# A change to a kernel

A Trainium2 kernel in raw Bass. Each change is traced through the code before it is run; then its result is given, and at the end why.

## The inputs

The reference program's inputs, by name, type and shape:

~~~text
x: float32 [32, 64, 256]
ctx_1024: float32 [32, 64, 128]
fside_BxSx2_0: float32 [32, 64, 2]
L0_xattn_Wq: float32 [256, 256]
L0_xattn_Wkv: float32 [128, 512]
L0_xattn_Wout: float32 [256, 256]
L0_xattn_bout: float32 [256]
L0_ffn_gamma: float32 [256]
L0_ffn_beta: float32 [256]
L0_ffn_mu: float32 [256, 16, 128]
L0_ffn_scale: float32 [1]
L0_ffn_W1: float32 [16, 256, 64]
L0_ffn_b1: float32 [16, 64]
L0_ffn_W2: float32 [16, 64, 256]
L0_ffn_b2: float32 [16, 256]
~~~

## The kernel

This version passes the check below. Parts that the changes do not touch are left out, as marked.

~~~python
import concourse.bass as bass
from concourse import mybir
from contextlib import ExitStack
F32 = mybir.dt.float32
F32R = mybir.dt.float32r
ALU = mybir.AluOpType
ACT = mybir.ActivationFunctionType
AX = mybir.AxisListType
P = 128
BATCH, SEQ, DIM, CDIM = 32, 64, 256, 128
TILES = BATCH * SEQ // P
KD = DIM // P
HEADS, HD = 32, 8
EXPERTS, SLOTS, HID = 16, 128, 64
ES = EXPERTS * SLOTS
AHEAD = 4
BANK = 512
LN_EPS = 1e-5
L2_EPS = 1e-12
ROPE_FREQ = (1.0, 0.01)
SAFE = 80.0
GROUPS = 4
HC = HID + 1
VC = HD + 1
VBUF = 3
NQ = 4
LATE = 5
def wait(eng, sem, value):
    if isinstance(value, int) and value <= 0:
        return
    eng.wait_ge(sem, value)
def build(nc, x, ctx_in, pos, Wq, Wkv, Wout, bout, gamma, beta, mu, scale, W1, b1, W2, b2, out):
    ctx = ExitStack()
    with ctx:
        def sb(name, *shape, dt=F32):
            return ctx.enter_context(nc.sbuf_tensor(name, list(shape), dt))
        def split(name, *shape):
            return sb(name + "_h", *shape, dt=F32R), sb(name + "_l", *shape, dt=F32R)
        def sem(name):
            return ctx.enter_context(nc.semaphore(name))
        ident = sb("ident", P, P)
        ones = sb("ones", P, P)
        wqkv = split("wqkv", P, KD + 2, DIM)
        wo = sb("wo", P, KD, DIM)
        mu_raw = sb("mu_raw", P, KD, ES)
        mun = split("mun", P, KD, ES)
        w12_raw = sb("w12_raw", P, 2, ES)
        w1 = split("w1", P, KD, EXPERTS * HID)
        w2 = split("w2", P, EXPERTS // 2, DIM)
        mu_r = sb("mu_r", P, 5, EXPERTS)
        b2s = sb("b2s", 96, DIM)
        b2w = sb("b2w", 96, DIM, dt=F32R)
        boutb = sb("boutb", P, DIM)
        scaleb = sb("scaleb", P, 1)
        nshift = sb("nshift", P, 1)
# ... lines 56 to 59 left out
        sinb = sb("sinb", P, TILES, 8)
        mhalf = sb("mhalf", P, TILES)
        threehalf = sb("threehalf", P, TILES)
        hmask = sb("hmask", P, 4)
        warm = sb("warm", P, 1)
        hmask_g = sb("hmask_g", P, 16)
        xa = sb("xa", P, TILES, DIM)
        ctile = sb("ctile", P, 8, CDIM)
        st1 = sb("st1", P, TILES, 6)
        ln1 = sb("ln1", P, 8, TILES)
        xl = sb("xl", P, 2, DIM)
        xn = sb("xn", P, 2, DIM)
        xT = split("xT", P, 2, 3, P)
        ra = sb("ra", P, 64, 8)
        rb = sb("rb", P, 64, 8)
        qkr = sb("qkr", P, 2, DIM)
        qT = sb("qT", P, 2, P)
        kT = sb("kT", P, 2, 4, P)
        vw = sb("vw", P, VBUF, 2, HEADS // 2, 2 * VC)
        mx = sb("mx", P, GROUPS, 8)
        pb = sb("pb", P, 2, GROUPS, 8, SEQ)
        pT = sb("pT", P, 16, P)
        rc = sb("rc", P, HEADS)
        on = sb("on", P, DIM)
        oT = sb("oT", P, DIM)
# ... lines 85 to 88 left out
        rn = sb("rn", P, 2)
        xlT = split("xlT", P, KD, P)
        eb = sb("eb", P, EXPERTS, SLOTS)
        es = sb("es", P, EXPERTS)
        es3 = sb("es3", P, 96)
        rs = sb("rs", P, 2, 2)
        rh = sb("rh", P, EXPERTS, 2)
        gT = split("gT", P, EXPERTS // 2, P)
        esT = sb("esT", 96, P, dt=F32R)
        bank = [ctx.enter_context(nc.psum_tensor(f"bank{i}", [P, BANK], F32)) for i in range(8)]
        x_loaded = [sem("x_loaded0"), sem("x_loaded1")]
        wqkv_loaded = sem("wqkv_loaded")
        small_loaded = sem("small_loaded")
        wo_loaded = sem("wo_loaded")
# ... lines 103 to 114 left out
        rope_ready = sem("rope_ready")
        musq_ready = sem("musq_ready")
        muss_ready = sem("muss_ready")
        muss_clamped = sem("muss_clamped")
        mur_step = sem("mur_step")
        mur_ready = sem("mur_ready")
        rb_filled = sem("rb_filled")
        rb_ready = sem("rb_ready")
        muscale_step = sem("muscale_step")
        split_step = sem("split_step")
        w12_ready = sem("w12_ready")
        mu_ready = sem("mu_ready")
        wqkv_step = sem("wqkv_step")
        wqkv_ready = sem("wqkv_ready")
        shift_step = sem("shift_step")
        shift_ready = sem("shift_ready")
        st1_ready = sem("st1_ready")
        var1_step = sem("var1_step")
        var1_ready = sem("var1_ready")
        r1_step = sem("r1_step")
        r1_ready = sem("r1_ready")
        xn_ready = sem("xn_ready")
        xb_ready = sem("xb_ready")
        xT_filled = sem("xT_filled")
        xT_split = sem("xT_split")
        xT_ready = sem("xT_ready")
        qk_filled = sem("qk_filled")
        v_filled = sem("v_filled")
        ropeab_done = sem("ropeab_done")
        qk_roped = sem("qk_roped")
        v_ready = sem("v_ready")
        q_filled = sem("q_filled")
        k_filled = sem("k_filled")
        q_ready = sem("q_ready")
        k0_ready = sem("k0_ready")
        k1_ready = sem("k1_ready")
        hmask_step = sem("hmask_step")
# ... lines 152 to 210 left out
        out_d = out.rearrange("b s d -> (b s) d").rearrange("(t p) d -> p t d", p=P)
        def row(v, n):
            return v.rearrange("(a d) -> a d", a=1).broadcast_to([P, n])
        PER = BANK // (2 * HC)
        HG = [range(i, min(i + PER, EXPERTS)) for i in range(0, EXPERTS, PER)]
        GG = [(HG[i][0], HG[min(i + 1, len(HG) - 1)][-1] + 1) for i in range(0, len(HG), 2)]
        LB0 = (0, 1, 2, 5)
        HB = (4, 5, 0, 1, 2, 3)
        GB = (6, 4)
        NT = 16
        def flat(t):
            return (t if isinstance(t, bass.AP) else t[:]).rearrange("p a b -> p (a b)")
        wqkv_raw = flat(pT)[:, 0:(KD + 2) * DIM].rearrange("p (k n) -> p k n", n=DIM)
        w1_raw, w2_raw = w12_raw[:, 0, :], w12_raw[:, 1, :]
        musq = [flat(eb), w12_raw[:, 0, :]]
        mu_rb = flat(eb)
        eblk = flat(pT).rearrange("p (m e j) -> p m e j", m=4, j=32)
        eT = mu_raw[:, 0, :].rearrange("p (a e j) -> p a e j", a=4, j=32)
        b1b = mu_raw[:, 1, 0:EXPERTS * HID].rearrange("p (e h) -> p e h", h=HID)
        gammab = mu_raw[:, 1, 1024:1024 + DIM]
        betab = mu_raw[:, 1, 1024 + DIM:1024 + 2 * DIM]
        w12f = flat(w12_raw)
        XW = EXPERTS * 2 * HC
        xw = w12f[:, 0:XW].rearrange("p (e c) -> p e c", c=2 * HC)
        yo = w12f[:, XW:XW + 2 * DIM].rearrange("p (a d) -> p a d", d=DIM)
# ... lines 236 to 239 left out
        def _(sp):
            def load_ctx(i, t0, t1):
                wait(sp, xT_filled, t1 - 8)
                sp.dma_start(ctile[:, t0 % 8:t0 % 8 + t1 - t0, :], ctx_d[:, t0:t1, :]).then_inc(ctx_loaded[i], 16)
            def turn_blocks(t):
                sp.wait_ge(eblk_ready, t * 4 + 4)
                wait(sp, g_filled, t * 2)
                for a in range(4):
                    for m in range(4):
                        sp.dma_start(eT[32 * m:32 * m + 32, a], eblk[32 * a:32 * a + 32, m]).then_inc(eT_loaded, 16)
            def store(t, p):
                sp.wait_ge(yo_ready, t + 1)
                sp.dma_start(out_d[:, t, :], yo[:, p, :]).then_inc(stored[p], 16)
            sp.dma_start(xa[:, 0:AHEAD, :], x_d[:, 0:AHEAD, :]).then_inc(x_loaded[0], 16)
            load_ctx(0, 0, 8)
            sp.dma_start(posb[:], pos_d).then_inc(pos_loaded, 16)
            sp.dma_start(wqkv_raw[:, 0:KD, :], Wq.rearrange("(k p) n -> p k n", p=P)).then_inc(wqkv_loaded, 16)
            sp.dma_start(wqkv_raw[:, KD:KD + 2, :], Wkv.rearrange("p (k n) -> p k n", k=2)).then_inc(wqkv_loaded, 16)
            sp.dma_start(xa[:, AHEAD:TILES, :], x_d[:, AHEAD:TILES, :]).then_inc(x_loaded[1], 16)
            sp.dma_start(scaleb[:], row(scale, 1)).then_inc(small_loaded, 16)
            sp.dma_start(boutb[:], row(bout, DIM)).then_inc(bout_loaded, 16)
            for k in range(KD):
                sp.dma_start(w1_raw[:, k * 1024:(k + 1) * 1024].rearrange("p (e h) -> p e h", h=HID),
                             W1[:, k * P:(k + 1) * P, :].rearrange("e p h -> p e h")).then_inc(w12_loaded, 16)
            sp.dma_start(w2_raw.rearrange("p (k d) -> p k d", d=DIM),
                         W2.rearrange("e h d -> (e h) d").rearrange("(k p) d -> p k d", p=P)).then_inc(w12_loaded, 16)
            sp.dma_start(wo[:], Wout.rearrange("(k p) n -> p k n", p=P)).then_inc(wo_loaded, 16)
            sp.dma_start(mu_raw[:], mu.rearrange("(k p) e s -> p k (e s)", p=P)).then_inc(mu_loaded, 16)
            load_ctx(1, 8, 12)
            load_ctx(2, 12, 16)
            sp.wait_ge(mu_ready, NQ * KD)
            sp.dma_start(b1b.rearrange("p e h -> p (e h)"), row(b1.rearrange("e h -> (e h)"), EXPERTS * HID))\
                .then_inc(wb_loaded, 16)
            sp.wait_ge(b2_cleared, 2)
            for r in (0, 32, 64):
                sp.dma_start(b2s[r:r + EXPERTS, :], b2).then_inc(wb_loaded, 16)
            sp.dma_start(gammab, row(gamma, DIM)).then_inc(wb_loaded, 16)
            sp.dma_start(betab, row(beta, DIM)).then_inc(wb_loaded, 16)
            for t in range(TILES):
                turn_blocks(t)
                if t:
                    store(t - 1, (t - 1) % 2)
            store(TILES - 1, 1)
            for p in range(2):
                sp.wait_ge(stored[p], 16 * TILES // 2)
        @block.gpsimd
        def _(pool):
# ... lines 287 to 309 left out
            def norm_x(t):
                wait(pool, xT_filled, t - 1)
                g.tensor_scalar(xn[:, t % 2, :], xa[:, t, :], ln1[:, 4, t].unsqueeze(1), ln1[:, 6, t].unsqueeze(1),
                                ALU.subtract, ALU.mult).then_inc(xn_ready, 1)
            def add_bout(t):
                g.tensor_tensor(xa[:, t, :], xa[:, t, :], boutb[:], ALU.add).then_inc(xb_ready, 1)
            def rope_sums(t):
                pool.wait_ge(ropeab_done, t * 2 + 2)
                wait(pool, q_filled, t)
                for e in range(2):
                    g.tensor_tensor(qkr[:].rearrange("p a (n e) -> p (a n) e", e=2)[:, :, e],
                                    ra[:].rearrange("p h (c e) -> p (h c) e", e=2)[:, :, e],
                                    rb[:].rearrange("p h (c e) -> p (h c) e", e=2)[:, :, 1 - e],
                                    ALU.add).then_inc(qk_roped, 1)
            def deviations(L, t0, t1, step, base, done):
                rsqrt(L[:, 5, t0:t1], L[:, 6, t0:t1], (L[:, 1, t0:t1], L[:, 3, t0:t1], L[:, 7, t0:t1]), step, base)\
                    .then_inc(done, 1)
            def split_pool(raw, halves, base, done):
                high, low = halves
                g.tensor_copy(high, raw).then_inc(split_step, 1)
                pool.wait_ge(split_step, base + 1)
                g.tensor_tensor(low, raw, high.bitcast(F32), ALU.subtract).then_inc(done, 1)
            def split_w(j):
                raw, halves, c = (w1_raw, w1, j) if j < NQ else (w2_raw, w2, j - NQ)
                if j == 0:
                    pool.wait_ge(w12_loaded, 48)
                cols = slice(c * BANK, (c + 1) * BANK)
                split_pool(raw[:, cols], [flat(h)[:, cols] for h in halves], j, w12_ready)
            def square_mu(c):
                if c == 0:
                    pool.wait_ge(mu_loaded, 16)
                cols = slice(c * BANK, (c + 1) * BANK)
                for k in range(KD):
                    g.tensor_tensor(musq[k][:, cols], mu_raw[:, k, cols], mu_raw[:, k, cols], ALU.mult)\
                        .then_inc(musq_ready, 1)
                pool.wait_ge(musq_ready, c * 3 + 2)
                g.tensor_tensor(musq[0][:, cols], musq[0][:, cols], musq[1][:, cols], ALU.add).then_inc(musq_ready, 1)
            def mu_norms():
                pool.wait_ge(muss_clamped, NQ)
                R = [mu_r[:, i, :] for i in range(5)]
                rsqrt(R[0], R[1], (R[2], R[3], R[4]), mur_step, 0).then_inc(mur_ready, 1)
            def clear_xw():
                g.memset(w12f[:, 0:XW], 0.0).then_inc(xw_step, 1)
                pool.wait_ge(xw_step, 1)
                for b in range(2):
                    g.memset(xw[64 * b:64 * b + 64, :, b * HC + HID:b * HC + HC], 1.0).then_inc(xw_const, 1)
                pool.wait_ge(xw_const, 2)
            def scale_mu(c, k):
                if k == 0:
                    pool.wait_ge(rb_ready, c + 1)
                cols, n = slice(c * BANK, (c + 1) * BANK), c * KD + k
                g.tensor_tensor(mu_raw[:, k, cols], mu_raw[:, k, cols], mu_rb[:, cols], ALU.mult)\
                    .then_inc(muscale_step, 1)
                pool.wait_ge(muscale_step, n + 1)
                split_pool(mu_raw[:, k, cols], [h[:, k, cols] for h in mun], 2 * NQ + n, mu_ready)
            def step(s, *work):
                if s + 1 < TILES:
                    rope_sums(s + 1)
                if s + 3 < TILES:
                    norm_x(s + 3)
                    add_bout(s + 3)
                for what, at in work:
                    what(*at)
# ... lines 373 to 400 left out
            def affine(t, p):
                pool.wait_ge(z_ready, t + 1)
                g.tensor_tensor(xl[:, p, :], xl[:, p, :], gammab, ALU.mult).then_inc(aff_step, 1)
                pool.wait_ge(aff_step, t + 1)
                g.tensor_tensor(xl[:, p, :], xl[:, p, :], betab, ALU.add).then_inc(xl_ready, 1)
            def spread_sums(t):
                pool.wait_ge(es_ready, t + 1)
                wait(pool, esT_filled, t)
                g.tensor_tensor(es3[:].rearrange("p (r c) -> p r c", r=3)[:, :, 0:EXPERTS],
                                es[:].unsqueeze(1).broadcast_to([P, 3, EXPERTS]),
                                ones[:, 0:3 * EXPERTS].rearrange("p (r c) -> p r c", r=3), ALU.mult)                    .then_inc(es3_ready, 1)
            def row_scale(t, p):
                s = sm2[:, p, :]
                pool.wait_ge(ss_clamped, t + 1)
                rsqrt(s[:, 0:1], s[:, 3:4], (s[:, 1:2], s[:, 2:3], s[:, 4:5]), rn_step, t * 6).then_inc(rn_step, 1)
                pool.wait_ge(rn_step, t * 6 + 6)
                wait(pool, e_ready, (t - 1) * 4)
                g.tensor_tensor(rn[:, p:p + 1], s[:, 3:4], scaleb[:], ALU.mult).then_inc(rn_ready, 1)
# ... lines 419 to 424 left out
            pool.wait_ge(b2_split, 1)
            g.tensor_tensor(b2w[32:64, :], b2s[32:64, :], b2w[32:64, :].bitcast(F32), ALU.subtract).then_inc(b2_ready, 1)
            pool.wait_ge(b2_ready, 1)
            for t in range(2):
# ... lines 429 to 433 left out
                    deviations(ln2, TILES - LATE, TILES, r2_step, 5, r2_ready)
            with pool.Fori(1, TILES // 2 - 1) as i:
                for p in range(2):
                    spread_sums(i * 2 + p)
                    row_scale(i * 2 + p + 1, 1 - p)
                    affine(i * 2 + p + 2, p)
            spread_sums(TILES - 2)
            row_scale(TILES - 1, 1)
            spread_sums(TILES - 1)
        @block.scalar
        def _(act):
            a = nc.scalar
            act.wait_ge(wqkv_loaded, 32)
            a.copy(flat(wqkv[0]), flat(wqkv_raw)).then_inc(wqkv_step, 1)
            act.wait_ge(ang_ready, 1)
            a.activation(ang[:], ang[:], ACT.Sin).then_inc(sin_ready, 1)
            def exp_group(t, gr):
                act.wait_ge(sub_done, t * 4 + gr + 1)
                g = pb[:, t % 2, gr].rearrange("p h k -> p (h k)")
                a.activation(g, g, ACT.Exp, scale=HD ** -0.5).then_inc(p_ready, 1)
            def pT_copy(t, gr):
                act.wait_ge(pT_filled, t * 4 + gr + 1)
                if gr == 0:
                    wait(act, o_filled, t)
                a.copy(pT[:, 4 * gr:4 * gr + 4, :].rearrange("p a b -> p (a b)"), bank[6 + gr % 2][:])\
                    .then_inc(pT_ready, 1)
            def v_copy(t):
                act.wait_ge(v_filled, t + 1)
                wait(act, o_filled, t - VBUF + 1)
                for b in range(2):
                    for j in range(2):
                        src = bank[6][64 * b:64 * b + 64, 0:DIM].rearrange(
                            "p (n j d) -> p n j d", j=2, d=HD)[:, :, j, :]
                        a.copy(vw[64 * j:64 * j + 64, t % VBUF, b, :, j * VC:j * VC + HD], src).then_inc(v_ready, 1)
            def q_copy(t):
                act.wait_ge(q_filled, t + 1)
                wait(act, s_filled, t * 4)
                a.copy(qT[:], bank[6][:, DIM:2 * DIM].rearrange("p (j n) -> p j n", j=2)).then_inc(q_ready, 1)
            def k1_copy(t):
                for j in range(4):
                    a.activation(kT[:, 1, j, :], bank[5][:, 3 * P:4 * P], ACT.Copy, scale=hmask[:, j:j + 1])\
                        .then_inc(k1_ready, 1)
            def oT_copy(t, b=5):
                act.wait_ge(onT_filled, t + 1)
                a.copy(oT[:], bank[b][:, 0:DIM]).then_inc(oT_ready, 1)
            def xT_high(t):
                act.wait_ge(xT_filled, t + 1)
                a.copy(flat(xT[0][:, t % 2]), bank[7][:, 0:3 * P]).then_inc(xT_split, 1)
            def rb_copy(c):
                act.wait_ge(rb_filled, c + 1)
                a.copy(mu_rb[:, c * BANK:(c + 1) * BANK], bank[6][:]).then_inc(rb_ready, 1)
            def step(s, norms=None):
                if s >= 1:
                    pT_copy(s - 1, 3)
                if norms is not None:
                    rb_copy(norms)
                exp_group(s, 0)
                if s + 2 < TILES:
                    xT_high(s + 2)
                if s + 1 < TILES:
                    v_copy(s + 1)
                else:
                    act.wait_ge(w12_ready, 2 * NQ)
                    sumsq(0, 0)
                    xlT_high(0)
                exp_group(s, 1)
                if s + 1 < TILES:
                    q_copy(s + 1)
                    k1_copy(s + 1)
                pT_copy(s, 0)
                exp_group(s, 2)
                if s >= 1:
                    oT_copy(s - 1)
                pT_copy(s, 1)
                exp_group(s, 3)
                pT_copy(s, 2)
            def sumsq(t, p):
                act.wait_ge(xl_ready, t + 1)
                a.activation(sq, xl[:, p, :], ACT.Square, accum_out=ss[:, p:p + 1]).then_inc(ss_ready, 1)
            def slot_exps(t, p, chunks=range(4), banks=HB):
                if 0 in chunks:
                    act.wait_ge(rn_ready, t + 1)
                    wait(act, es_ready, t)
                for c in chunks:
                    act.wait_ge(l_filled, t * 4 + c + 1)
                    a.activation(eb[:, 4 * c:4 * c + 4, :].rearrange("p a b -> p (a b)"), bank[banks[c]][:], ACT.Exp,
                                 scale=rn[:, p:p + 1], bias=nshift[:]).then_inc(e_ready, 1)
            def xlT_high(t):
                act.wait_ge(xlT_filled, t + 1)
                a.copy(flat(xlT[0]), bank[6][:, 0:DIM]).then_inc(xlT_split, 1)
            def gelus(t):
                for i, (e0, e1) in enumerate(GG):
                    act.wait_ge(hn_ready, t * len(HG) + min(2 * i + 2, len(HG)))
                    a.activation(hb[:, e0:e1], hb[:, e0:e1], ACT.Gelu).then_inc(h_ready, 1)
            def gT_high(t):
                act.wait_ge(esT_filled, t + 1)
                a.copy(esT[:], bank[7][0:96, 0:P]).then_inc(esT_split, 1)
                for c in range(2):
                    act.wait_ge(g_filled, t * 2 + c + 1)
                    a.copy(gT[0][:, 4 * c:4 * c + 4, :].rearrange("p a b -> p (a b)"), bank[GB[c]][:])\
                        .then_inc(gT_split, 1)
            def ffn_step(s, p, last=False, sums=True):
                if not last:
                    xlT_high(s + 1)
                gelus(s)
                if not last:
                    slot_exps(s + 1, 1 - p)
                gT_high(s)
                if sums:
                    sumsq(s + 2, p)
            act.wait_ge(consts_dve, 3)
            xT_high(0)
            v_copy(0)
            xT_high(1)
            q_copy(0)
            act.wait_ge(hmask_step, 2)
            k1_copy(0)
            a.activation(warm[:], hmask[:, 0:1], ACT.Exp).then_inc(warmed, 1)
            for s in range(TILES):
                step(s, s - 8 if 8 <= s < 8 + NQ else None)
            act.wait_ge(shift_ready, 1)
            slot_exps(0, 0, (0, 1), LB0)
            pT_copy(TILES - 1, 3)
            slot_exps(0, 0, (2, 3), LB0)
            oT_copy(TILES - 1, 4)
            sumsq(1, 1)
            with act.Fori(0, TILES // 2 - 1) as i:
                for p in range(2):
                    ffn_step(i * 2 + p, p)
            ffn_step(TILES - 2, 0, sums=False)
            ffn_step(TILES - 1, 1, last=True, sums=False)
        @block.vector
        def _(dve):
# ... lines 567 to 572 left out
            def moments(st, L, t0, t1, var_scale, var_bias, step, base, done):
                L = [L[:, i, t0:t1] for i in range(8)]
                st = [st[:, t0:t1, i] for i in range(6)]
                v.tensor_tensor(L[0], st[1], st[4], ALU.add).then_inc(step, 1)
                v.tensor_tensor(L[1], st[1], st[4], ALU.subtract).then_inc(step, 1)
                v.tensor_tensor(L[2], st[2], st[5], ALU.add).then_inc(step, 1)
                dve.wait_ge(step, base + 3)
# ... lines 580 to 592 left out
            PI = 3.141592653589793
            PI32 = 3.1415925
            TURN_HI, ROUND = 6.28125, 12582912.0
            TURN_LO = 2 * PI - TURN_HI
# ... lines 597 to 602 left out
            v.tensor_scalar(turns[:], ang[:], 1 / (2 * PI), ROUND, ALU.mult, ALU.add).then_inc(ang_step, 1)
            dve.wait_ge(ang_step, 4)
            v.tensor_scalar(turns[:], turns[:], ROUND, None, ALU.subtract).then_inc(ang_step, 1)
            dve.wait_ge(ang_step, 5)
            af, tf = (z[:].rearrange("p a t c f -> p (a t c f)") for z in (ang, turns))
            v.scalar_tensor_tensor(out=af, in0=tf, scalar=-TURN_HI, in1=af, op0=ALU.mult, op1=ALU.add)\
                .then_inc(ang_step, 1)
            dve.wait_ge(ang_step, 6)
            v.scalar_tensor_tensor(out=af, in0=tf, scalar=-TURN_LO, in1=af, op0=ALU.mult, op1=ALU.add)\
                .then_inc(ang_step, 1)
            dve.wait_ge(ang_step, 7)
            v.tensor_scalar(af, af, PI32, -PI32, ALU.min, ALU.max).then_inc(ang_ready, 1)
            def xT_low(t):
                dve.wait_ge(xT_split, t + 1)
                v.tensor_tensor(flat(xT[1][:, t % 2]), bank[7][:, 0:3 * P], flat(xT[0][:, t % 2]).bitcast(F32), ALU.subtract)\
                    .then_inc(xT_ready, 1)
            def rope_products(t):
                dve.wait_ge(qk_filled, t + 1)
                src = bank[4][:].rearrange("p (h c) -> p h c", c=8)
                v.tensor_tensor(ra[:], src, cosb[:, t, :].unsqueeze(1).broadcast_to([P, 64, 8]), ALU.mult)\
                    .then_inc(ropeab_done, 1)
                v.tensor_tensor(rb[:], src, sinb[:, t, :].unsqueeze(1).broadcast_to([P, 64, 8]), ALU.mult)\
                    .then_inc(ropeab_done, 1)
            def k_copy(t):
                dve.wait_ge(k_filled, t + 1)
                v.tensor_tensor(kT[:, 0], bank[4][:, 3 * P:4 * P].unsqueeze(1).broadcast_to([P, 4, P]),
                                hmask[:].unsqueeze(2).broadcast_to([P, 4, P]), ALU.mult).then_inc(k0_ready, 1)
            def softmax_max(t, gr):
                dve.wait_ge(s_filled, t * 4 + gr + 1)
                v.reduce_max(mx[:, gr, :], bank[gr][:].rearrange("p (h k) -> p h k", k=SEQ), AX.X)\
                    .then_inc(max_done, 1)
            def softmax_sub(t, gr):
                dve.wait_ge(max_done, t * 4 + gr + 1)
                v.tensor_tensor(pb[:, t % 2, gr], bank[gr][:].rearrange("p (h k) -> p h k", k=SEQ),
                                mx[:, gr, :].unsqueeze(2).broadcast_to([P, 8, SEQ]), ALU.subtract)\
                    .then_inc(sub_done, 1)
            def normalise(t):
                dve.wait_ge(o_filled, t + 1)
                o = bank[4][:, 0:HEADS * VC].rearrange("p (h c) -> p h c", c=VC)
                v.reciprocal(rc[:], o[:, :, HD]).then_inc(rc_done, 1)
                dve.wait_ge(rc_done, t + 1)
                v.tensor_tensor(on[:].rearrange("p (h d) -> p h d", d=HD), o[:, :, 0:HD],
                                rc[:].unsqueeze(2).broadcast_to([P, HEADS, HD]), ALU.mult).then_inc(on_ready, 1)
            def residual(t, b=5):
                dve.wait_ge(a_filled, t + 1)
                dve.wait_ge(xb_ready, t + 1)
                v.tensor_tensor(xa[:, t, :], bank[b][:, 0:DIM], xa[:, t, :], ALU.add).then_inc(x1_ready, 1)
            def stats(t):
                dve.wait_ge(x1_ready, t + 1)
                v.bn_stats(st2[:, t, :], xa[:, t, :]).then_inc(st2_ready, 1)
            def mu_clamp(q):
                dve.wait_ge(muss_ready, q + 1)
                v.tensor_scalar(mu_r[:, 0, 4 * q:4 * q + 4], bank[7][:, 3 * P:3 * P + 4], L2_EPS * L2_EPS, None, ALU.max)\
                    .then_inc(muss_clamped, 1)
            def step(s, norms=None):
                if s + 1 < TILES:
                    rope_products(s + 1)
                softmax_max(s, 0)
                softmax_sub(s, 0)
                if s + 1 == TILES:
                    xlT_copy(0)
                    clamp(0, 0)
                softmax_max(s, 1)
                if s >= 2:
                    residual(s - 2)
                softmax_sub(s, 1)
                if s + 2 < TILES:
                    xT_low(s + 2)
                if norms is not None:
                    mu_clamp(norms)
                softmax_max(s, 2)
                softmax_sub(s, 2)
                if s >= 1:
                    normalise(s - 1)
                if s + 1 < TILES:
                    k_copy(s + 1)
                softmax_max(s, 3)
                softmax_sub(s, 3)
                if s >= 2:
                    stats(s - 2)
            def center(t, p):
                wait(dve, xlT_filled, t - 1)
                v.tensor_scalar(xl[:, p, :], xa[:, t, :], ln2[:, 4, t].unsqueeze(1), ln2[:, 6, t].unsqueeze(1),
                                ALU.subtract, ALU.mult).then_inc(z_ready, 1)
            def clamp(t, p):
                dve.wait_ge(ss_ready, t + 1)
                wait(dve, rn_ready, t - 1)
                v.tensor_scalar(sm2[:, p, 0:1], ss[:, p:p + 1], L2_EPS * L2_EPS, None, ALU.max)\
                    .then_inc(ss_clamped, 1)
            def xlT_copy(t):
                dve.wait_ge(xlT_split, t + 1)
                v.tensor_tensor(flat(xlT[1]), bank[6][:, 0:DIM], flat(xlT[0]).bitcast(F32), ALU.subtract)\
                    .then_inc(xlT_ready, 1)
            dve.wait_ge(wqkv_step, 1)
            v.tensor_tensor(flat(wqkv[1]), flat(wqkv_raw), flat(wqkv[0]).bitcast(F32), ALU.subtract)\
                .then_inc(wqkv_ready, 1)
            xT_low(0)
            dve.wait_ge(sin_ready, 1)
            for e in range(2):
                dst = cosb[:].rearrange("p t (c f e) -> p t c f e", c=2, f=2)[:, :, :, :, e]
                v.tensor_copy(dst.rearrange("p t c f -> p (t c) f"), ang[:, 0].rearrange("p t c f -> p (t c) f"))\
                    .then_inc(rope_ready, 1)
                dst = sinb[:].rearrange("p t (c f e) -> p t c f e", c=2, f=2)[:, :, :, :, e]
                v.tensor_scalar(dst.rearrange("p t c f -> p (t c) f"), ang[:, 1].rearrange("p t c f -> p (t c) f"),
                                1.0 - 2.0 * e, None, ALU.mult).then_inc(rope_ready, 1)
            dve.wait_ge(x_loaded[1], 16)
            for t in range(AHEAD, AHEAD + 6):
                v.bn_stats(st1[:, t, :], xa[:, t, :]).then_inc(st1_ready, 1)
            dve.wait_ge(rope_ready, 4)
            rope_products(0)
            xT_low(1)
            dve.wait_ge(consts_pool, 4)
            v.reduce_sum(hmask_g[:], ident[:].rearrange("p (n d) -> p n d", d=HD), AX.X).then_inc(hmask_step, 1)
            dve.wait_ge(hmask_step, 1)
            v.reduce_sum(hmask[:], hmask_g[:].rearrange("p (g j) -> p j g", j=4), AX.X).then_inc(hmask_step, 1)
            for t in range(AHEAD + 6, TILES):
                v.bn_stats(st1[:, t, :], xa[:, t, :]).then_inc(st1_ready, 1)
                if t == AHEAD + 8:
                    dve.wait_ge(hmask_step, 2)
                    k_copy(0)
            for s in range(TILES - 1):
                if s == 1:
                    dve.wait_ge(st1_ready, TILES)
# ... lines 726 to 742 left out
            def xw_copy(t, c):
                dve.wait_ge(xw_filled, t * 2 + c + 1)
                for b in range(2):
                    rows = slice(64 * b, 64 * b + 64)
                    v.tensor_tensor(xw[rows, 8 * c:8 * c + 8, b * HC:b * HC + HID],
                                    bank[2 + c][rows].rearrange("p (e h) -> p e h", h=HID),
                                    b1b[rows, 8 * c:8 * c + 8, :], ALU.add).then_inc(xw_ready, 1)
            def turn_e(t, c):
                dve.wait_ge(e_ready, t * 4 + c + 1)
                if c == 0:
                    wait(dve, eT_loaded, t * NT * 16)
                v.transpose(eblk[:, :, 4 * c:4 * c + 4, :].rearrange("p m e j -> p e m j"),
                            eb[:, 4 * c:4 * c + 4, :].rearrange("p e (m j) -> p e m j", j=32)).then_inc(eblk_ready, 1)
            def sum_e(t, c):
                if c == 0:
                    wait(dve, es3_ready, t)
                ins = v.reduce_sum(es[:, 4 * c:4 * c + 4], eb[:, 4 * c:4 * c + 4, :], AX.X)
                if c == 3:
                    ins.then_inc(es_ready, 1)
            def row_sum(t, p):
                dve.wait_ge(es_ready, t + 1)
                v.reduce_sum(rs[:, p, 0:1], es[:], AX.X).then_inc(rs_step, 1)
                dve.wait_ge(rs_step, t * 2 + 1)
                v.reciprocal(rs[:, p, 1:2], rs[:, p, 0:1]).then_inc(rs_step, 1)
# ... lines 767 to 776 left out
            def gT_low(t):
                for c in range(2):
                    high, low = (h[:, 4 * c:4 * c + 4, :].rearrange("p a b -> p (a b)") for h in gT)
                    dve.wait_ge(gT_split, t * 2 + c + 1)
                    v.tensor_tensor(low, bank[GB[c]][:], high.bitcast(F32), ALU.subtract).then_inc(gT_ready, 1)
                    if c == 0:
                        dve.wait_ge(esT_split, t + 1)
                        v.tensor_tensor(esT[64:96, :], bank[7][64:96, 0:P], esT[64:96, :].bitcast(F32),
                                        ALU.subtract).then_inc(esT_ready, 1)
            def finish(t, p):
                dve.wait_ge(y_filled, t + 1)
                dve.wait_ge(rs_step, t * 2 + 2)
                wait(dve, stored[p], (t - p) * 8)
                v.scalar_tensor_tensor(out=yo[:, p, :], in0=bank[7][:, 0:DIM], scalar=rs[:, p, 1:2], in1=xa[:, t, :],
                                       op0=ALU.mult, op1=ALU.add).then_inc(yo_ready, 1)
            def ffn_step(s, p, last=False, ahead=True, first=False):
                if not first:
                    finish(s - 1, 1 - p)
# ... lines 795 to 798 left out
                if ahead:
                    center(s + 2, p)
                if not last:
                    for c in range(4):
                        turn_e(s + 1, c)
                        sum_e(s + 1, c)
                gT_low(s)
                if not last:
                    row_sum(s + 1, 1 - p)
                    xw_copy(s + 1, 0)
# ... lines 809 to 823 left out
            row_sum(0, 0)
            ffn_step(0, 0, first=True)
            dve.wait_ge(st2_ready, TILES)
            moments(st2, ln2, TILES - LATE, TILES, 1 + LN_EPS, LN_EPS * LN_EPS, var_step, 7, var_ready)
# ... lines 828 to 832 left out
            ffn_step(TILES - 2, 0, ahead=False)
            ffn_step(TILES - 1, 1, last=True, ahead=False)
            finish(TILES - 1, 1)
        @block.tensor
        def _(pe):
            mm = nc.tensor.matmul
            pe.wait_ge(consts_pool, 4)
            def mm3(o, a, b, first=True, last=True):
                mm(o, a[1], b[0], start=first, stop=False)
                mm(o, a[0], b[1], start=False, stop=False)
                return mm(o, a[0], b[0], start=False, stop=last)
            def transpose_x(t):
                pe.wait_ge(xn_ready, t + 1)
                pe.wait_ge(ctx_loaded[0 if t < 8 else t // 4 - 1], 16)
                if t == 1:
                    pe.wait_ge(xT_ready, 1)
                wait(pe, pT_ready, (t - 2) * 4)
                for k in range(KD):
                    nc.tensor.transpose(bank[7][:, k * P:(k + 1) * P], xn[:, t % 2, k * P:(k + 1) * P], ident[:])
                nc.tensor.transpose(bank[7][:, 2 * P:3 * P], ctile[:, t % 8, :], ident[:]).then_inc(xT_filled, 1)
            def project_qk(t):
                pe.wait_ge(xT_ready, t + 1)
                if t <= 2:
                    wait(pe, ropeab_done, t * 2)
                wait(pe, on_ready, t - 2)
                wait(pe, k0_ready, t)
                for k in range(KD):
                    mm3(bank[4][:, 0:DIM], [h[:, t % 2, k, :] for h in xT], [h[:, k, :] for h in wqkv],
                        first=(k == 0), last=(k == KD - 1))
                mm3(bank[4][:, DIM:2 * DIM], [h[:, t % 2, KD, :] for h in xT], [h[:, KD, :] for h in wqkv])\
                    .then_inc(qk_filled, 1)
            def project_v(t):
                wait(pe, pT_ready, (t - 1) * 4 - 1)
                if t == 1:
                    pe.wait_ge(v_ready, 4)
                mm3(bank[6][:, 0:DIM], [h[:, t % 2, KD, :] for h in xT], [h[:, KD + 1, :] for h in wqkv])\
                    .then_inc(v_filled, 1)
            def transpose_kq(t):
                pe.wait_ge(qk_roped, t * 2 + 2)
                if t == 0:
                    pe.wait_ge(ropeab_done, 2)
                nc.tensor.transpose(bank[4][:, 3 * P:4 * P], qkr[:, 1, 0:P], ident[:]).then_inc(k_filled, 1)
                wait(pe, x1_ready, t - 2)
                nc.tensor.transpose(bank[5][:, 3 * P:4 * P], qkr[:, 1, P:2 * P], ident[:])
                pe.wait_ge(v_ready, t * 4 + 4)
                for j in range(2):
                    m = nc.tensor.transpose(bank[6][:, (2 + j) * P:(3 + j) * P], qkr[:, 0, j * P:(j + 1) * P],
                                            ident[:])
                m.then_inc(q_filled, 1)
            def logits(t):
# ... lines 883 to 886 left out
                for half in range(2):
                    for b in range(2):
                        for g in range(GROUPS):
                            rows, cols = slice(32 * g, 32 * g + 32), slice(64 * b, 64 * b + 64)
                            m = mm(bank[g][cols, 256 * half:256 * half + 256].rearrange("p (j n) -> p j n", j=4),
                                   qT[rows, half, cols], kT[rows, half, :, cols], start=True, stop=True)
                            if half and b:
                                m.then_inc(s_filled, 1)
            def transpose_p(t, gr):
# ... lines 896 to 900 left out
                if gr == 1:
                    pe.wait_ge(xT_ready, min(t + 3, TILES))
                    if 3 <= t < 3 + NQ:
                        pe.wait_ge(muss_clamped, t - 2)
# ... lines 905 to 911 left out
            def attend(t, g0):
# ... lines 913 to 917 left out
                for g in (g0, g0 + 1):
                    for half in range(2):
                        for r in range(2):
                            n = (half * GROUPS + g) * 2 + r
                            for b in range(2):
                                m = mm(bank[4][64 * b:64 * b + 64, n * 2 * VC:(n + 1) * 2 * VC],
                                       pT[:, 4 * g + 2 * half + r, 64 * b:64 * b + 64], vw[:, t % VBUF, b, n, :],
                                       start=True, stop=True)
                if g0:
                    m.then_inc(o_filled, 1)
            def transpose_o(t, b=5):
                pe.wait_ge(on_ready, t + 1)
                pe.wait_ge(k1_ready, min(t + 3, TILES) * 4)
                wait(pe, x1_ready, t - 1 if b == 5 else 0)
                if t + 1 == TILES:
                    pe.wait_ge(xlT_ready, 1)
                for k in range(KD):
                    m = nc.tensor.transpose(bank[b][:, k * P:(k + 1) * P], on[:, k * P:(k + 1) * P], ident[:])
                m.then_inc(onT_filled, 1)
            def project_out(t, b=5):
                pe.wait_ge(oT_ready, t + 1)
                for k in range(KD):
                    m = mm(bank[b][:, 0:DIM], oT[:, k * P:(k + 1) * P], wo[:, k, :], start=(k == 0), stop=(k == KD - 1))
                m.then_inc(a_filled, 1)
            def mu_sums(q):
                pe.wait_ge(musq_ready, q * 3 + 3)
                for e in range(4):
                    c = 4 * q + e
                    m = mm(bank[7][:, 3 * P + e:3 * P + e + 1], musq[0][:, c * SLOTS:(c + 1) * SLOTS], ones[:, 0:1],
                           start=True, stop=True)
                m.then_inc(muss_ready, 1)
            def spread_norms(c):
                pe.wait_ge(mur_ready, 1)
                pe.wait_ge(pT_ready, (8 + c) * 4 - 1)
                for e in range(4):
                    m = mm(bank[6][:, e * SLOTS:(e + 1) * SLOTS],
                           mu_r[:, 1, 4 * c + e].unsqueeze(1).broadcast_to([P, P]), ident[:], start=True, stop=True)
                m.then_inc(rb_filled, 1)
            def step(s):
                logits(s)
                if s >= 1:
                    transpose_p(s - 1, 3)
                if 8 <= s < 8 + NQ:
                    spread_norms(s - 8)
                if s >= 2:
                    if s == 2:
                        pe.wait_ge(wo_loaded, 16)
                    project_out(s - 2)
                if s >= 1:
                    pe.wait_ge(pT_ready, s * 4)
                if 3 <= s < 3 + NQ:
                    mu_sums(s - 3)
                if s + 2 < TILES:
                    transpose_x(s + 2)
                if 8 <= s < 8 + NQ:
                    pe.wait_ge(rb_ready, s - 7)
                if s + 1 < TILES:
                    project_v(s + 1)
                else:
                    pe.wait_ge(pT_ready, s * 4 - 1)
                    transpose_xl(0, 0)
                if s >= 1:
                    attend(s - 1, 0)
                if s + 1 < TILES:
                    transpose_kq(s + 1)
                if s >= 1:
                    attend(s - 1, 2)
                if s + 1 == TILES:
                    pe.wait_ge(mu_ready, NQ * KD)
                transpose_p(s, 0)
                if s + 1 == TILES:
                    pe.wait_ge(sub_done, s * 4 + 1)
                    slot_logits(0, (0,), LB0)
                transpose_p(s, 1)
                if s >= 1:
                    transpose_o(s - 1)
                if s + 2 < TILES:
                    project_qk(s + 2)
                if s + 1 == TILES:
                    pe.wait_ge(sub_done, s * 4 + 2)
                    slot_logits(0, (1,), LB0)
                transpose_p(s, 2)
            def transpose_xl(t, p):
                pe.wait_ge(xl_ready, t + 1)
                for k in range(KD):
                    m = nc.tensor.transpose(bank[6][:, k * P:(k + 1) * P], xl[:, p, k * P:(k + 1) * P], ident[:])
                m.then_inc(xlT_filled, 1)
            def slot_logits(t, chunks=range(4), banks=HB):
                pe.wait_ge(xlT_ready, t + 1)
                for c in chunks:
                    if banks is HB:
                        pe.wait_ge(hn_ready, (t - 1) * len(HG) + c + 1)
                    for k in range(KD):
                        m = mm3(bank[banks[c]][:], [h[:, k, :] for h in xlT],
                                [h[:, k, c * BANK:(c + 1) * BANK] for h in mun], first=(k == 0), last=(k == KD - 1))
                    m.then_inc(l_filled, 1)
            def expand(t, c):
                if c == 0:
                    pe.wait_ge(e_ready, t * 4 + 3)
                for k in range(KD):
                    m = mm3(bank[2 + c][:], [h[:, k, :] for h in xlT],
                            [h[:, k, c * BANK:(c + 1) * BANK] for h in w1], first=(k == 0), last=(k == KD - 1))
                m.then_inc(xw_filled, 1)
            def dispatch(t):
                pe.wait_ge(xw_ready, t * 4 + 4)
                pe.wait_ge(e_ready, t * 4 + 4)
                for i, gr in enumerate(HG):
                    for n, e in enumerate(gr):
                        m = mm(bank[HB[i]][:, n * 2 * HC:(n + 1) * 2 * HC], eb[:, e, :], xw[:, e, :],
                               start=True, stop=True)
                    m.then_inc(h_filled, 1)
            def combine(t, last):
                pe.wait_ge(es3_ready, t + 1)
                wait(pe, yo_ready, t)
                nc.tensor.transpose(bank[7][0:96, 0:P], es3[:], ident[:])\
                    .then_inc(esT_filled, 1)
                pe.wait_ge(eT_loaded, t * NT * 16 + NT * 16)
                if not last:
                    pe.wait_ge(e_ready, t * 4 + 5)
                for c in range(2):
                    pe.wait_ge(h_ready, t * len(GG) + c + 2)
                    for i in range(4):
                        for b in range(2):
                            for r in range(2):
                                e = 8 * c + 2 * i + r
                                m = mm(bank[GB[c]][64 * r:64 * r + 64, i * P + b * 64:i * P + b * 64 + 64],
                                       hb[:, e, b, :], eT[:, 2 * b:2 * b + 2, e, :], start=True, stop=True)
                    m.then_inc(g_filled, 1)
            def contract(t):
                pe.wait_ge(esT_ready, t + 1)
                for i in range(EXPERTS // 2):
                    if i == 4:
                        if isinstance(t, int) and t == 0:
                            pe.wait_ge(b2_ready, 1)
                        mm(bank[7][:, 0:DIM], esT[:], b2w[:], start=False, stop=False)
                    pe.wait_ge(gT_ready, t * 2 + i // 4 + 1)
                    m = mm3(bank[7][:, 0:DIM], [h[:, i, :] for h in gT], [h[:, i, :] for h in w2],
                            first=(i == 0), last=(i == EXPERTS // 2 - 1))
                m.then_inc(y_filled, 1)
            def ffn_step(s, p, last=False, first=False):
                if first:
                    pe.wait_ge(x1_ready, TILES)
                if not last:
                    transpose_xl(s + 1, 1 - p)
                dispatch(s)
                if not last:
                    slot_logits(s + 1)
                combine(s, last)
                if not last:
                    expand(s + 1, 0)
                    expand(s + 1, 1)
                contract(s)
            transpose_x(0)
            pe.wait_ge(wqkv_ready, 1)
            project_qk(0)
            project_v(0)
            transpose_x(1)
            transpose_kq(0)
            project_qk(1)
            for s in range(TILES):
                step(s)
            pe.wait_ge(sub_done, TILES * 4 - 1)
            slot_logits(0, (2,), LB0)
            transpose_p(TILES - 1, 3)
            project_out(TILES - 2)
            attend(TILES - 1, 0)
# ... lines 1084 to 1092 left out
            project_out(TILES - 1, 4)
            ffn_step(0, 0, first=True)
            ffn_step(1, 1)
            with pe.Fori(1, TILES // 2 - 1) as i:
                for p in range(2):
                    ffn_step(i * 2 + p, p)
            ffn_step(TILES - 2, 0)
            ffn_step(TILES - 1, 1, last=True)
_INS = ['x', 'ctx_1024', 'fside_BxSx2_0', 'L0_xattn_Wq', 'L0_xattn_Wkv', 'L0_xattn_Wout', 'L0_xattn_bout',
        'L0_ffn_gamma', 'L0_ffn_beta', 'L0_ffn_mu', 'L0_ffn_scale', 'L0_ffn_W1', 'L0_ffn_b1', 'L0_ffn_W2',
        'L0_ffn_b2']
def kernel(**inputs):
# ... lines 1105 to 1110 left out
    for name in _INS:
        a = _np.ascontiguousarray(inputs[name])
        arrays[f"in_{name}"] = a
        args.append(nc.dram_tensor(f"in_{name}", a.shape, _mybir.dt.from_np(a.dtype), kind="ExternalInput").ap())
    out = nc.dram_tensor("out", (BATCH, SEQ, DIM), F32, kind="ExternalOutput").ap()
# ... lines 1116 to 1119 left out
~~~

## The check

Each version is built for the chip and then run in the instruction-level simulator with its race detector on. The run must end, and the outputs must be finite and agree with the reference within bounds. A version can fail by a data race, a semaphore race, a deadlock, NaN or inf, wrong values, a read of memory that it has not written, or a refusal by the build. The simulator fills memory that was never written with NaN and refuses most reads of bytes that still belong to an earlier tile.

## Change 1, to the kernel above

~~~diff
--- before.py
+++ after.py
@@ -40,7 +40,7 @@
             return ctx.enter_context(nc.semaphore(name))
         ident = sb("ident", P, P)
         ones = sb("ones", P, P)
-        wqkv = split("wqkv", P, KD + 2, DIM)
+        wqkv = sb("wqkv", P, KD + 2, DIM)
         wo = sb("wo", P, KD, DIM)
         mu_raw = sb("mu_raw", P, KD, ES)
         mun = split("mun", P, KD, ES)
@@ -69,7 +69,7 @@
         ln1 = sb("ln1", P, 8, TILES)
         xl = sb("xl", P, 2, DIM)
         xn = sb("xn", P, 2, DIM)
-        xT = split("xT", P, 2, 3, P)
+        xT = sb("xT", P, 2, 3, P)
         ra = sb("ra", P, 64, 8)
         rb = sb("rb", P, 64, 8)
         qkr = sb("qkr", P, 2, DIM)
@@ -124,8 +124,6 @@
         split_step = sem("split_step")
         w12_ready = sem("w12_ready")
         mu_ready = sem("mu_ready")
-        wqkv_step = sem("wqkv_step")
-        wqkv_ready = sem("wqkv_ready")
         shift_step = sem("shift_step")
         shift_ready = sem("shift_ready")
         st1_ready = sem("st1_ready")
@@ -136,7 +134,6 @@
         xn_ready = sem("xn_ready")
         xb_ready = sem("xb_ready")
         xT_filled = sem("xT_filled")
-        xT_split = sem("xT_split")
         xT_ready = sem("xT_ready")
         qk_filled = sem("qk_filled")
         v_filled = sem("v_filled")
@@ -220,7 +217,6 @@
         NT = 16
         def flat(t):
             return (t if isinstance(t, bass.AP) else t[:]).rearrange("p a b -> p (a b)")
-        wqkv_raw = flat(pT)[:, 0:(KD + 2) * DIM].rearrange("p (k n) -> p k n", n=DIM)
         w1_raw, w2_raw = w12_raw[:, 0, :], w12_raw[:, 1, :]
         musq = [flat(eb), w12_raw[:, 0, :]]
         mu_rb = flat(eb)
@@ -253,8 +249,8 @@
             sp.dma_start(xa[:, 0:AHEAD, :], x_d[:, 0:AHEAD, :]).then_inc(x_loaded[0], 16)
             load_ctx(0, 0, 8)
             sp.dma_start(posb[:], pos_d).then_inc(pos_loaded, 16)
-            sp.dma_start(wqkv_raw[:, 0:KD, :], Wq.rearrange("(k p) n -> p k n", p=P)).then_inc(wqkv_loaded, 16)
-            sp.dma_start(wqkv_raw[:, KD:KD + 2, :], Wkv.rearrange("p (k n) -> p k n", k=2)).then_inc(wqkv_loaded, 16)
+            sp.dma_start(wqkv[:, 0:KD, :], Wq.rearrange("(k p) n -> p k n", p=P)).then_inc(wqkv_loaded, 16)
+            sp.dma_start(wqkv[:, KD:KD + 2, :], Wkv.rearrange("p (k n) -> p k n", k=2)).then_inc(wqkv_loaded, 16)
             sp.dma_start(xa[:, AHEAD:TILES, :], x_d[:, AHEAD:TILES, :]).then_inc(x_loaded[1], 16)
             sp.dma_start(scaleb[:], row(scale, 1)).then_inc(small_loaded, 16)
             sp.dma_start(boutb[:], row(bout, DIM)).then_inc(bout_loaded, 16)
@@ -443,8 +439,6 @@
         @block.scalar
         def _(act):
             a = nc.scalar
-            act.wait_ge(wqkv_loaded, 32)
-            a.copy(flat(wqkv[0]), flat(wqkv_raw)).then_inc(wqkv_step, 1)
             act.wait_ge(ang_ready, 1)
             a.activation(ang[:], ang[:], ACT.Sin).then_inc(sin_ready, 1)
             def exp_group(t, gr):
@@ -476,9 +470,9 @@
             def oT_copy(t, b=5):
                 act.wait_ge(onT_filled, t + 1)
                 a.copy(oT[:], bank[b][:, 0:DIM]).then_inc(oT_ready, 1)
-            def xT_high(t):
+            def xT_copy(t):
                 act.wait_ge(xT_filled, t + 1)
-                a.copy(flat(xT[0][:, t % 2]), bank[7][:, 0:3 * P]).then_inc(xT_split, 1)
+                a.copy(flat(xT[:, t % 2]), bank[7][:, 0:3 * P]).then_inc(xT_ready, 1)
             def rb_copy(c):
                 act.wait_ge(rb_filled, c + 1)
                 a.copy(mu_rb[:, c * BANK:(c + 1) * BANK], bank[6][:]).then_inc(rb_ready, 1)
@@ -489,7 +483,7 @@
                     rb_copy(norms)
                 exp_group(s, 0)
                 if s + 2 < TILES:
-                    xT_high(s + 2)
+                    xT_copy(s + 2)
                 if s + 1 < TILES:
                     v_copy(s + 1)
                 else:
@@ -542,9 +536,9 @@
                 if sums:
                     sumsq(s + 2, p)
             act.wait_ge(consts_dve, 3)
-            xT_high(0)
+            xT_copy(0)
             v_copy(0)
-            xT_high(1)
+            xT_copy(1)
             q_copy(0)
             act.wait_ge(hmask_step, 2)
             k1_copy(0)
@@ -612,10 +606,6 @@
                 .then_inc(ang_step, 1)
             dve.wait_ge(ang_step, 7)
             v.tensor_scalar(af, af, PI32, -PI32, ALU.min, ALU.max).then_inc(ang_ready, 1)
-            def xT_low(t):
-                dve.wait_ge(xT_split, t + 1)
-                v.tensor_tensor(flat(xT[1][:, t % 2]), bank[7][:, 0:3 * P], flat(xT[0][:, t % 2]).bitcast(F32), ALU.subtract)\
-                    .then_inc(xT_ready, 1)
             def rope_products(t):
                 dve.wait_ge(qk_filled, t + 1)
                 src = bank[4][:].rearrange("p (h c) -> p h c", c=8)
@@ -666,8 +656,6 @@
                 if s >= 2:
                     residual(s - 2)
                 softmax_sub(s, 1)
-                if s + 2 < TILES:
-                    xT_low(s + 2)
                 if norms is not None:
                     mu_clamp(norms)
                 softmax_max(s, 2)
@@ -693,10 +681,6 @@
                 dve.wait_ge(xlT_split, t + 1)
                 v.tensor_tensor(flat(xlT[1]), bank[6][:, 0:DIM], flat(xlT[0]).bitcast(F32), ALU.subtract)\
                     .then_inc(xlT_ready, 1)
-            dve.wait_ge(wqkv_step, 1)
-            v.tensor_tensor(flat(wqkv[1]), flat(wqkv_raw), flat(wqkv[0]).bitcast(F32), ALU.subtract)\
-                .then_inc(wqkv_ready, 1)
-            xT_low(0)
             dve.wait_ge(sin_ready, 1)
             for e in range(2):
                 dst = cosb[:].rearrange("p t (c f e) -> p t c f e", c=2, f=2)[:, :, :, :, e]
@@ -710,7 +694,6 @@
                 v.bn_stats(st1[:, t, :], xa[:, t, :]).then_inc(st1_ready, 1)
             dve.wait_ge(rope_ready, 4)
             rope_products(0)
-            xT_low(1)
             dve.wait_ge(consts_pool, 4)
             v.reduce_sum(hmask_g[:], ident[:].rearrange("p (n d) -> p n d", d=HD), AX.X).then_inc(hmask_step, 1)
             dve.wait_ge(hmask_step, 1)
@@ -857,15 +840,14 @@
                 wait(pe, on_ready, t - 2)
                 wait(pe, k0_ready, t)
                 for k in range(KD):
-                    mm3(bank[4][:, 0:DIM], [h[:, t % 2, k, :] for h in xT], [h[:, k, :] for h in wqkv],
-                        first=(k == 0), last=(k == KD - 1))
-                mm3(bank[4][:, DIM:2 * DIM], [h[:, t % 2, KD, :] for h in xT], [h[:, KD, :] for h in wqkv])\
+                    mm(bank[4][:, 0:DIM], xT[:, t % 2, k, :], wqkv[:, k, :], start=(k == 0), stop=(k == KD - 1))
+                mm(bank[4][:, DIM:2 * DIM], xT[:, t % 2, KD, :], wqkv[:, KD, :], start=True, stop=True)\
                     .then_inc(qk_filled, 1)
             def project_v(t):
                 wait(pe, pT_ready, (t - 1) * 4 - 1)
                 if t == 1:
                     pe.wait_ge(v_ready, 4)
-                mm3(bank[6][:, 0:DIM], [h[:, t % 2, KD, :] for h in xT], [h[:, KD + 1, :] for h in wqkv])\
+                mm(bank[6][:, 0:DIM], xT[:, t % 2, KD, :], wqkv[:, KD + 1, :], start=True, stop=True)\
                     .then_inc(v_filled, 1)
             def transpose_kq(t):
                 pe.wait_ge(qk_roped, t * 2 + 2)
@@ -1068,7 +1050,7 @@
                     expand(s + 1, 1)
                 contract(s)
             transpose_x(0)
-            pe.wait_ge(wqkv_ready, 1)
+            pe.wait_ge(wqkv_loaded, 32)
             project_qk(0)
             project_v(0)
             transpose_x(1)
~~~

### Trace

1. The hunks in order.
- `wqkv` becomes one F32 tensor [128, 4, 256].
- `xT` becomes one F32 tensor [128, 2, 3, 128].
- Semaphores `wqkv_step`, `wqkv_ready` and `xT_split` are removed.
- The alias `wqkv_raw` over `pT` is removed, and the Wq and Wkv DMAs write `wqkv` directly, still on `wqkv_loaded`.
- ScalarE loses `act.wait_ge(wqkv_loaded, 32)` and the copy.
- `xT_high` becomes `xT_copy`: bank7[0:384] goes to `xT[:, t % 2]` and increments `xT_ready`.
- VectorE loses `xT_low` with its wait on `xT_split`, its calls, and the wqkv subtract.
- `project_qk` and `project_v` use single `mm` into bank4 and bank6.
- TensorE waits `wqkv_loaded, 32` in place of `wqkv_ready, 1`.

2. Weights. Two DMAs add 16 each, so 32 is reached only when both have landed. TensorE waits for 32 before `project_qk(0)`, and every later read follows in its queue. `pT` no longer holds the raw weights, so one hazard disappears.

3. Operands and flags. F32 by F32 `mm` already appears with `oT`, `wo` in `project_out`; both operands are SBUF and the output is 256 columns of an F32 PSUM bank. In `project_qk` the k=0 matmul starts, k=1 accumulates and stops, then the second group starts on columns 256:512. The Trainium skill, page "PSUM — Partial Sum Buffer", states that a start clears only the written-bits, not data. The first group has ended by then, so its sums stay. SBUF use shrinks.

4. `xT_ready` counts. There is one increment per tile, now from ScalarE: tiles 0 and 1 in the prologue, s+2 in step s up to tile 15, 16 in total. `project_qk(t)` waits t+1. `transpose_x(1)` waits 1, which now means ScalarE has finished reading bank7 for tile 0. The counts agree.

5. Overwrite of `xT[:, t % 2]`. `xT_copy(t)` waits `xT_filled >= t+1`, raised by the last transpose of `transpose_x(t)` in step t-2. `project_qk(t-2)` was issued in step t-4 and `project_v(t-2)` in step t-3, both earlier on TensorE. The same PSUM page states that matmuls complete in program order, which closes this; the earlier ScalarE write had this ordering as well.

6. bank7 rewrite by `transpose_x(t+1)` after `xT_copy(t)`. In step t-2, `transpose_p(t-2, 1)` waits `xT_ready >= min(t+1, 16)`, and it precedes step t-1 in the queue. For t=2, step 0 waits 3 before `transpose_x(3)` in step 1. The same wait guards `mu_sums` one step later. Closed.

7. What did `xT_low` order on VectorE? In `step` the sequence was `xT_low(s + 2)` and then `mu_clamp(norms)`. The wait `xT_split >= s+3` meant two things: ScalarE's read of bank7[0:384] had finished, and through `xT_filled` TensorE's `transpose_x(s+2)` writes into bank7 had finished. `mu_clamp` reads `bank[7][:, 3 * P:3 * P + 4]`, the same bank on all 128 partitions. Its only own wait is `dve.wait_ge(muss_ready, q + 1)`.

8. Which step calls `mu_clamp(q)`? The VectorE call site is left out. The printed TensorE lines place it: `mu_sums(s - 3)` runs for s=3..6, and `transpose_p(t, 1)` waits `muss_clamped >= t - 2` for t=3..6. So `mu_clamp(0)` must finish before TensorE passes `transpose_p(3, 1)`. It cannot be in VectorE step 4, because `softmax_max(4, 0)` needs `logits(4)`, which comes after that wait. It cannot be in step 2, because it would block ahead of `softmax_sub(2, 2)`, which TensorE's step 2 needs before it reaches `mu_sums(0)`. Hence q = s-3 in step s.

9. Step 3 by hand. TensorE issues `logits(3)`, then `project_out(1)`, waits `pT_ready >= 12`, and runs `mu_sums(0)`, which raises `muss_ready` to 1. It then goes directly to `transpose_x(5)`, three transposes into bank7 columns 0:384. Those wait `xn_ready >= 6`, `ctx_loaded[0]` and `pT_ready >= 12`; none depends on `muss_clamped`.
VectorE before `mu_clamp(0)` waits `qk_filled >= 5` (from `project_qk(4)`), `s_filled >= 14` (from `logits(3)`), `a_filled >= 2` (from `project_out(1)`), `xb_ready >= 2`, `max_done`, and `muss_ready >= 1`. Every TensorE signal among these is raised before `transpose_x(5)`. The first signal after it would be `k_filled` in `k_copy(4)`, which comes later in the VectorE step.
Does a TensorE wait put the transposes after the clamp? `muss_clamped >= 1` is awaited only at `transpose_p(3, 1)`, after `transpose_x(5)`. The increment on `muss_ready` therefore releases the VectorE read at the moment the TensorE writes to the same bank begin, and nothing orders the two.

10. Do disjoint columns save it? The bytes differ: columns 384:388 against 0:384. The PSUM page states that two different engines on one bank and quadrant collide even on disjoint columns, readers against readers included, and that guarding must be by bank. The pair `mu_clamp(0)` and `transpose_x(5)` meets that description. So does `mu_clamp(0)` with `xT_copy(5)`: ScalarE waits only `xT_filled >= 6`, and VectorE no longer waits for that copy. The same two pairs recur at s=4, 5 and 6 with tiles 6, 7 and 8.

11. Earlier places. `project_v(1)` reads `xT[:, 1]` after `project_qk(1)` waited `xT_ready >= 2`. `project_qk(0)` into bank4 is followed by `rope_products(0)` on `qk_filled`, unchanged. The removed `xT_low(0)` and `xT_low(1)` preceded `bn_stats` and `hmask_g` work that has its own waits, `x_loaded[1]` and `consts_pool`.
One more chain: `xT_ready >= t+3` formerly implied VectorE progress to `softmax_sub(t, 1)`. `transpose_p(t, 1)` consumes `pb` group 1 through `exp_group`, which waits `sub_done >= 4t+2`; the wait lines of `transpose_p` are left out. `project_qk(s+2)` overwrites bank4 after `transpose_o(s-1)` waited `on_ready >= s`, and it waits `k0_ready >= s+2` itself. That covers `rope_products(s+1)`, which precedes `k_copy(s+1)`.

12. `ra` and `rb`: `rope_products(1)` overwrites them after `rope_sums(0)` on GpSimd. `qk_filled >= 2` follows `transpose_kq(0)`, which waited `qk_roped >= 2`. That chain survives.

13. Deadlock. Waits were only removed or moved to an earlier producer. `xT_copy(s+2)` sits where `xT_high` sat, so no cycle is added. Plain F32 products replace a three-term approximation of them, so the values should stay within bounds.

14. Weighing. The build, the counts and the values look sound. The fault found is the loss of the `xT_split` wait ahead of `mu_clamp`, which leaves a VectorE read of bank7 unordered against TensorE's transposes and ScalarE's copy in steps 3 to 6. The ordering is missing on every schedule. A pass remains possible if the detector tracks bytes only. The forecast is a data race in the form of a PSUM bank conflict on bank7, first at `mu_clamp(0)` in step 3.

Verdict before the run: it fails with a data race (chance of passing: 17 in 100).

### Result

The version failed with a data race.

~~~text
PsumBankConflict: PSUM bank conflict (core 0): DVE READ(bank7) and the earlier PE WRITE(bank7) both use PSUM bank 7, partitions 0-31, and nothing orders them: the earlier instruction is PE instruction #241 and engine DVE is only synchronized with PE instructions through #238.
Prior Instruction I-3044 :  PE Matmult out=[dt.float32@bank7_set+256:[[512, 128], [1, 128]]] in=[dt.float32@ident_set:[[128, 128], [1, 128]], dt.float32@ctile_set+640:[[1024, 128], [1, 128]]] start_tensor_calc=True stop_tensor_calc=True is_transpose=True tile_size=(128, 128) tile_position=(0, 0)  update:S[xT_filled]++1
Current Instruction I-1745 : DVE TensorScalarPtr wait:S[muss_ready]>=1 out=[dt.float32@mu_r_set:[[80, 128], [1, 4]]] in=[dt.float32@bank7_set+384:[[512, 128], [1, 4]], 0.000000000000000000000001] op0=AluOpType.max reverse0=False op1=AluOpType.bypass reverse1=False apply_transpose=False is_tensor_scalar_addr=False is_scalar_tensor_tensor=False is_tensor_tensor_scan=False negate_second_output=False  update:S[muss_clamped]++1
~~~

## Trying a fix

Steps 7, 9 and 10 found it: the PE WRITE, instruction #241, is the last transpose of `transpose_x(5)`; the DVE READ is `mu_clamp(0)`, synchronized only through #238 by `muss_ready`. The repair can supply the bank-7 ordering that the wait in `xT_low(s + 2)` gave.

~~~diff
--- before.py
+++ after.py
@@ -658,4 +658,5 @@
                 softmax_sub(s, 1)
                 if norms is not None:
+                    dve.wait_ge(xT_ready, s + 3)
                     mu_clamp(norms)
                 softmax_max(s, 2)
~~~

The count `s + 3` is raised by `xT_copy(s + 2)`, itself after `transpose_x(s + 2)`, so both other accesses to bank 7 end before the clamp. The copy needs only `sub_done` for group 0 from VectorE in that step, already issued, so no cycle appears. The later `transpose_p(s, 1)` still waits for `muss_clamped`. The remaining risk is an ordering through the removed VectorE `xT_low` that the left-out waits do not replace; it looks small. Chance of passing: 87 in 100.

The patched version passed the check.

The run confirms that ordering `mu_clamp` behind `xT_copy(s + 2)` clears the conflict and that no other fault appears in the check; the patched version was not run on a chip. It is a cure: the wait orders the bank-7 accesses themselves. It gives up the clamp's overlap with the transposes and the copy, which the original kernel did not have either. The single F32 products of the change are kept whole.

## Why change 1 failed

The deciding rule is that two engines must not access one PSUM bank and quadrant unordered, whichever columns they use; it stands in the message and in the Trainium skill, "PSUM — Partial Sum Buffer". In the original kernel the wait of `xT_low(s + 2)` on `xT_split`, just ahead of `mu_clamp(norms)`, supplied that order. A chip would be harmed where the accesses overlap: that page gives a collision error and mostly wrong read data (not run).

The trace in hindsight. No error in the trace bears on the result. Steps 7, 9 and 10 decided it and hold.

Step 8 inferred q = s − 3 with the call site of `mu_clamp` and some waits of `transpose_p` left out; `ctile` offset 640, slot 5 × 128, agrees with it for q = 0. Step 11 also rested on left-out waits, and step 3 took F32 operands as legal from `project_out`; the patched version settles both, and step 13's values, for the check. The result settles step 14's doubt: the detector tracks banks.

The second pair, `mu_clamp(0)` against `xT_copy(5)`, is not in the message; the patched version orders it too, since `xT_copy` raises `xT_ready`.

To carry over. When a change deletes an instruction together with its wait, check the later instructions on that engine for orderings they inherited from it. For a PSUM read or write, test it against every other engine's access to the same bank and quadrant, disjoint columns included.
